# Reordered tail of the last batch: layer-norm statistics, gating and output on the Vector and GpSimd engines

A Trainium2 kernel in raw Bass, reviewed for correctness before it was run.

## The reference

~~~python
import numpy as np
import jax
import jax.numpy as jnp
def _softmax(x, axis=-1):
    return jax.nn.softmax(x, axis=axis)
def _gelu(x):
    return jax.nn.gelu(x, approximate=True)
def _silu(x):
    return jax.nn.silu(x)
def _sigmoid(x):
    return jax.nn.sigmoid(x)
def _layernorm(x, axis=-1, eps=1e-05):
    m = jnp.mean(x, axis=axis, keepdims=True)
    v = jnp.var(x, axis=axis, keepdims=True)
    return (x - m) / jnp.sqrt(v + eps)
def _scatter_add(tgt, idx, src, axis=0):
    return tgt.at[idx].add(src)
def _segment_sum(src, seg, n):
    return jax.ops.segment_sum(src, seg, n)
kernel_name = 'mk_recurrent_d1_jaxref_r4_5c8bf4'
def setup_inputs(seed: int=0):
    np.random.seed(seed)
    _w = jnp.asarray
    def _L0_attn_setup():
        import jax, jax.numpy as jnp
        import numpy as np
        N_EMBD = 256
        BLOCK_SIZE = 512
        B = 8
        LN_EPS = 1e-05
        def _mlp(x, W1, b1, W2, b2):
            h = jax.nn.gelu(x @ W1 + b1, approximate=False)
            return h @ W2 + b2
        key = jax.random.key(seed)
        ks = jax.random.split(key, 14)
        C = N_EMBD
        std = 0.02
        d = {'x': jax.random.normal(ks[0], (B, BLOCK_SIZE, C), dtype=jnp.float32)}
        names = ['q', 'k', 'v']
        i = 1
        for n in names:
            d[f'W1{n}'] = jax.random.normal(ks[i], (C, C), dtype=jnp.float32) * std
            i += 1
            d[f'b1{n}'] = jnp.zeros((C,), dtype=jnp.float32)
            d[f'W2{n}'] = jax.random.normal(ks[i], (C, C), dtype=jnp.float32) * std
            i += 1
            d[f'b2{n}'] = jnp.zeros((C,), dtype=jnp.float32)
        d['ln_w'] = jnp.ones((C,), dtype=jnp.float32)
        d['ln_b'] = jnp.zeros((C,), dtype=jnp.float32)
        return d
    _L0_attn_in = _L0_attn_setup()
    def _L0_ffn_setup():
        import jax, jax.numpy as jnp
        import numpy as np
        EPS = 1e-05
        def _quantize(W):
            gamma = jnp.mean(jnp.abs(W))
            return jnp.clip(jnp.round(W / (gamma + EPS)), -1.0, 1.0)
        key = jax.random.key(seed)
        k_x, k_w1, k_b1, k_w2, k_b2 = jax.random.split(key, 5)
        n_embd = 256
        d_ff = 4 * n_embd
        B, S = (4, 1024)
        bound1 = 1.0 / np.sqrt(n_embd)
        bound2 = 1.0 / np.sqrt(d_ff)
        x = jax.random.normal(k_x, (B, S, n_embd), dtype=jnp.float32)
        W1 = jax.random.uniform(k_w1, (d_ff, n_embd), jnp.float32, -bound1, bound1)
        b1 = jax.random.uniform(k_b1, (d_ff,), jnp.float32, -bound1, bound1)
        W2 = jax.random.uniform(k_w2, (n_embd, d_ff), jnp.float32, -bound2, bound2)
        b2 = jax.random.uniform(k_b2, (n_embd,), jnp.float32, -bound2, bound2)
        return {'x': x, 'W1': W1, 'b1': b1, 'W2': W2, 'b2': b2}
    _L0_ffn_in = _L0_ffn_setup()
    _d = {'L0_attn_x': _L0_attn_in['x'], 'L0_attn_W1q': _L0_attn_in['W1q'], 'L0_attn_b1q': _L0_attn_in['b1q'], 'L0_attn_W2q': _L0_attn_in['W2q'], 'L0_attn_b2q': _L0_attn_in['b2q'], 'L0_attn_W1k': _L0_attn_in['W1k'], 'L0_attn_b1k': _L0_attn_in['b1k'], 'L0_attn_W2k': _L0_attn_in['W2k'], 'L0_attn_b2k': _L0_attn_in['b2k'], 'L0_attn_W1v': _L0_attn_in['W1v'], 'L0_attn_b1v': _L0_attn_in['b1v'], 'L0_attn_W2v': _L0_attn_in['W2v'], 'L0_attn_b2v': _L0_attn_in['b2v'], 'L0_attn_ln_w': _L0_attn_in['ln_w'], 'L0_attn_ln_b': _L0_attn_in['ln_b'], 'L0_ffn_W1': _L0_ffn_in['W1'], 'L0_ffn_b1': _L0_ffn_in['b1'], 'L0_ffn_W2': _L0_ffn_in['W2'], 'L0_ffn_b2': _L0_ffn_in['b2']}
    _x0 = _d['L0_attn_x']
    _d['L0_attn_x'] = jax.random.normal(jax.random.fold_in(jax.random.key(seed), 1), (8, 512, 256), dtype=_x0.dtype)
    del _x0
    return _d
def reference(L0_attn_x, L0_attn_W1q, L0_attn_b1q, L0_attn_W2q, L0_attn_b2q, L0_attn_W1k, L0_attn_b1k, L0_attn_W2k, L0_attn_b2k, L0_attn_W1v, L0_attn_b1v, L0_attn_W2v, L0_attn_b2v, L0_attn_ln_w, L0_attn_ln_b, L0_ffn_W1, L0_ffn_b1, L0_ffn_W2, L0_ffn_b2):
    def _L0_attn_ref(x, W1q, b1q, W2q, b2q, W1k, b1k, W2k, b2k, W1v, b1v, W2v, b2v, ln_w, ln_b):
        import jax, jax.numpy as jnp
        import numpy as np
        N_EMBD = 256
        BLOCK_SIZE = 512
        B = 8
        LN_EPS = 1e-05
        def _mlp(x, W1, b1, W2, b2):
            h = jax.nn.gelu(x @ W1 + b1, approximate=False)
            return h @ W2 + b2
        Bsz, T, C = x.shape
        q = _mlp(x, W1q, b1q, W2q, b2q)
        k = _mlp(x, W1k, b1k, W2k, b2k)
        v = _mlp(x, W1v, b1v, W2v, b2v)
        scale = np.sqrt(N_EMBD * BLOCK_SIZE).astype(np.float32)
        scores = jnp.einsum('bid,bjd->bij', q, k) / scale
        mask = jnp.tril(jnp.ones((T, T), dtype=scores.dtype))
        scores = scores * mask
        out = jnp.einsum('bij,bjd->bid', scores, v)
        mu = jnp.mean(out, axis=-1, keepdims=True)
        var = jnp.mean(jnp.square(out - mu), axis=-1, keepdims=True)
        out = (out - mu) * jax.lax.rsqrt(var + LN_EPS) * ln_w + ln_b
        return out
    def _L0_ffn_ref(x, W1, b1, W2, b2):
        import jax, jax.numpy as jnp
        import numpy as np
        EPS = 1e-05
        def _quantize(W):
            gamma = jnp.mean(jnp.abs(W))
            return jnp.clip(jnp.round(W / (gamma + EPS)), -1.0, 1.0)
        Wq1 = _quantize(W1)
        Wq2 = _quantize(W2)
        h = jax.nn.relu(jnp.einsum('bsd,fd->bsf', x, Wq1) + b1)
        out = jnp.einsum('bsf,df->bsd', h, Wq2) + b2
        return out
    x = L0_attn_x
    xn = _layernorm(x, axis=-1)
    s = _L0_attn_ref(xn, L0_attn_W1q, L0_attn_b1q, L0_attn_W2q, L0_attn_b2q, L0_attn_W1k, L0_attn_b1k, L0_attn_W2k, L0_attn_b2k, L0_attn_W1v, L0_attn_b1v, L0_attn_W2v, L0_attn_b2v, L0_attn_ln_w, L0_attn_ln_b)
    g = _silu(_L0_ffn_ref(xn, L0_ffn_W1, L0_ffn_b1, L0_ffn_W2, L0_ffn_b2))
    x = x + s * g
    return x
_drawn_inputs = setup_inputs
def setup_inputs(seed=0):
    import zlib
    import numpy as np
    out = dict(_drawn_inputs(seed))
    spreads = {'L0_attn_b1q': (0.0, 0.1),
     'L0_attn_b2q': (0.0, 0.1),
     'L0_attn_b1k': (0.0, 0.1),
     'L0_attn_b2k': (0.0, 0.1),
     'L0_attn_b1v': (0.0, 0.1),
     'L0_attn_b2v': (0.0, 0.1),
     'L0_attn_ln_w': (1.0, 0.2),
     'L0_attn_ln_b': (0.0, 0.1)}
    factors = {'L0_ffn_b1': 23.693, 'L0_ffn_b2': 64.0}
    for name, (base, spread) in spreads.items():
        noise = np.random.default_rng([zlib.crc32(name.encode()), seed]).standard_normal(out[name].shape)
        drawn = base * np.exp(spread * noise) if base else spread * noise
        out[name] = jnp.asarray(drawn.astype(out[name].dtype))
    for name, factor in factors.items():
        out[name] = (out[name] * factor).astype(out[name].dtype)
    return out
~~~

## The kernel before

This version passed the check below.

~~~python
import concourse.bass as bass
from concourse import mybir
from contextlib import ExitStack
FP32 = mybir.dt.float32
FP32R = mybir.dt.float32r
ALU = mybir.AluOpType
ACT = mybir.ActivationFunctionType
P = 128
B, T, C = 8, 512, 256
F = 4 * C
TT = T // P
CK = C // P
FT = F // P
EPS = 1e-5
INV_SCALE = 1.0 / float((C * T) ** 0.5)
FULL = (("hi", "hi"), ("lo", "hi"), ("hi", "lo"))
AT_L1, AT_F1, AT_K, AT_V, AT_D, AT_Y0, AT_S, AT_Y1, AT_XT, AT_O = 0, 6, 14, 16, 18, 19, 20, 24, 26, 28
FILLS, BANKS = 32, 8
S_COLS = [T - j * P for j in range(TT)]
S_AT = [sum(S_COLS[:j]) for j in range(TT)]
COL_B1, COL_B2, COL_F1 = 0, 6, 10
ROW_B2V, ROW_F2, ROW_LNW, ROW_LNB = range(4)
WARM_UP = 9
RING = 7
def gated_block(nc, x, w_qkv, w1t, w2t, cols, rows, out):
    ctx = ExitStack()
    with ctx:
        def sb(name, shape, dt=FP32):
            return ctx.enter_context(nc.sbuf_tensor(name, shape, dt))
        def sem(name):
            return ctx.enter_context(nc.semaphore(name))
        ident = sb("ident", [P, P])
        ones = sb("ones", [P, P])
        ones_r = sb("ones_r", [P, P], FP32R)
        causal = sb("causal", [P, P])
        neg_half = sb("neg_half", [P, TT])
        col = sb("col", [P, 18])
        row = sb("row", [P, 4, C])
        w = {"hi": sb("w_hi", [P, 5, CK, C], FP32R), "lo": sb("w_lo", [P, 5, CK, C], FP32R)}
        z_bias = sb("z_bias", [P, CK])
        d_weight = sb("d_weight", [P, CK])
        d_const = sb("d_const", [P, 1])
        w1q = sb("w1q", [P, CK, F], FP32R)
        w2q = sb("w2q", [P, FT, C], FP32R)
        abs_sum = sb("abs_sum", [P, 2])
        thr = sb("thr", [P, 2])
        neg_thr = sb("neg_thr", [P, 2])
        x_all = sb("x_all", [P, B, TT, C])
        xn = sb("xn", [P, TT, C])
        y = sb("y", [P, TT, C])
        gw = sb("gw", [P, TT, C])
        v32 = sb("v32", [P, TT, C])
        v = {"hi": sb("v_hi", [P, TT, C], FP32R), "lo": sb("v_lo", [P, TT, C], FP32R)}
        x_stats = sb("x_stats", [P, TT, 6])
        x_part = sb("x_part", [P, 4, TT])
        x_mean = sb("x_mean", [P, TT])
        x_var = sb("x_var", [P, TT])
        x_rstd = sb("x_rstd", [P, TT])
        o_stats = sb("o_stats", [P, TT, 6])
        o_part = sb("o_part", [P, 4, TT])
        o_mean = sb("o_mean", [P, TT])
        o_var = sb("o_var", [P, TT])
        o_rstd = sb("o_rstd", [P, TT])
        xT = {"hi": sb("xT_hi", [P, CK, T], FP32R), "lo": sb("xT_lo", [P, CK, T], FP32R)}
        act32 = sb("act32", [P, RING, T])
        g = {"hi": sb("g_hi", [P, 6, T], FP32R), "lo": sb("g_lo", [P, 6, T], FP32R)}
        r = {"hi": sb("r_hi", [P, FT, T], FP32R), "lo": sb("r_lo", [P, FT, T], FP32R)}
        z = {"hi": sb("z_hi", [P, CK, T], FP32R), "lo": sb("z_lo", [P, CK, T], FP32R)}
        e32 = sb("e32", [P, T])
        e = {"hi": sb("e_hi", [P, T], FP32R), "lo": sb("e_lo", [P, T], FP32R)}
        d = sb("d", [P, TT])
        s32 = sb("s32", [P, sum(S_COLS)])
        s = {"hi": sb("s_hi", [P, sum(S_COLS)], FP32R), "lo": sb("s_lo", [P, sum(S_COLS)], FP32R)}
        bank = [ctx.enter_context(nc.psum_tensor(f"bank{n}", [P, T], FP32)) for n in range(BANKS)]
        GAMMA = (bank[4][:, 0:1], bank[5][:, 0:1])
        FOLD_Z, FOLD_DW, FOLD_D = bank[7][:, 0:CK], bank[7][:, CK:2 * CK], bank[7][:, 2 * CK:2 * CK + 1]
        RAW1, RAW2 = B - 4, B - 2
        raw1 = x_all[:, RAW1:RAW1 + 2].rearrange("p a t c -> p (a t c)")
        raw2 = x_all[:, RAW2:RAW2 + 2].rearrange("p a t c -> p (a t c)")
        raw_qkv = act32[:, 0:6].rearrange("p n (k c) -> p n k c", k=CK)
        flags = s32[:, 0:F]
        abs_out = r["lo"][:, 0:4].rearrange("p a t -> p (a t)")
        x0_loaded = [sem(f"x0_loaded{h}") for h in range(2)]
        x_loaded, cols_loaded, rows_loaded = sem("x_loaded"), sem("cols_loaded"), sem("rows_loaded")
        qkv_loaded = [sem(f"qkv_loaded{n}") for n in range(6)]
        raw1_loaded, raw2_loaded = sem("raw1_loaded"), sem("raw2_loaded")
        ident_zero, consts_made, causal_filled = sem("ident_zero"), sem("consts_made"), sem("causal_filled")
        ones_rounded = sem("ones_rounded")
        w_hi_made, w_split, w2v_hi_made, w2v_split = (
            sem("w_hi_made"), sem("w_split"), sem("w2v_hi_made"), sem("w2v_split"))
        folded, fold_hi_made, fold_read = sem("folded"), sem("fold_hi_made"), sem("fold_read")
        abs_summed, gamma_summed, thr_made = sem("abs_summed"), sem("gamma_summed"), sem("thr_made")
        flags_made, w1_quantized, w2_quantized = sem("flags_made"), sem("w1_quantized"), sem("w2_quantized")
        x_stats_made, x_var_made, x_rstd_made, xn_made = (
            sem("x_stats_made"), sem("x_var_made"), sem("x_rstd_made"), sem("xn_made"))
        xT_summed, l1_summed, f1_summed, z_summed, d_summed, v_summed, y_summed, s_summed, o_summed = (
            sem(n) for n in ("xT_summed", "l1_summed", "f1_summed", "z_summed", "d_summed", "v_summed", "y_summed",
                             "s_summed", "o_summed"))
        l1_read, f1_read, d_read, v_read, y_read, s_read, o_read = (
            sem(n) for n in ("l1_read", "f1_read", "d_read", "v_read", "y_read", "s_read", "o_read"))
        xT_hi_made, xT_split = sem("xT_hi_made"), sem("xT_split")
        g_split, r_split = sem("g_split"), sem("r_split")
        e_half, e_made, e_hi_made, e_split = sem("e_half"), sem("e_made"), sem("e_hi_made"), sem("e_split")
        z_hi_made, z_split = sem("z_hi_made"), sem("z_split")
        v_hi_made, v_split = sem("v_hi_made"), sem("v_split")
        s_hi_made, s_split = sem("s_hi_made"), sem("s_split")
        silu_made, gw_made, gb_part, gb_made = sem("silu_made"), sem("gw_made"), sem("gb_part"), sem("gb_made")
        o_stats_made, o_var_made, o_rstd_made = sem("o_stats_made"), sem("o_var_made"), sem("o_rstd_made")
        out_made, stored = sem("out_made"), sem("stored")
        o_normalised, o_weighted, gated = sem("o_normalised"), sem("o_weighted"), sem("gated")
        STAGES = ((AT_L1, 6, l1_read, 6, 0), (AT_F1, FT, f1_read, FT, 0), (AT_K, 2, z_split, 2, 0),
                  (AT_V, 2, v_read, 2, 0), (AT_D, 1, d_read, TT, TT - 1), (AT_Y0, 1, y_read, 3, 0),
                  (AT_S, TT, s_read, TT, 0), (AT_Y1, 2, y_read, 3, 1), (AT_XT, CK, xT_split, CK, CK),
                  (AT_O, TT, o_read, TT, 0))
        def reading_of(at):
            for first, fills, read, per_batch, before in STAGES:
                if first <= at < first + fills:
                    return read, per_batch, before + at - first + 1
        block = ctx.enter_context(nc.Block())
        @block.sync
        def _(sp):
            def load_x(b):
                sp.dma_start(x_all[:, b], x[b].rearrange("(t p) c -> p t c", p=P)).then_inc(x_loaded, 16)
            def load_square(n):
                sp.dma_start(raw_qkv[:, n], w_qkv[n].rearrange("(k p) c -> p k c", p=P)).then_inc(qkv_loaded[n], 16)
            sp.dma_start(x_all[:, 0, 0:2], x[0, 0:2 * P].rearrange("(t p) c -> p t c", p=P)).then_inc(x0_loaded[0], 16)
            load_square(3)
            load_square(4)
            load_square(0)
            load_square(1)
            sp.dma_start(raw1.rearrange("p (k f) -> p k f", k=CK),
                         w1t.rearrange("(k p) f -> p k f", p=P)).then_inc(raw1_loaded, 16)
            load_square(2)
            sp.dma_start(raw2.rearrange("p (f c) -> p f c", f=FT),
                         w2t.rearrange("(f p) c -> p f c", p=P)).then_inc(raw2_loaded, 16)
            load_square(5)
            load_x(1)
            def load_up_to(end, start):
                with sp.Fori(start, end) as b:
                    sp.wait_ge(x_loaded, 16 * b - 16)
                    load_x(b)
            load_up_to(RAW1, 2)
            sp.wait_ge(w1_quantized, 2)
            load_up_to(RAW2, RAW1)
            sp.wait_ge(w2_quantized, 2)
            load_up_to(B, RAW2)
            def store(b, t, tiles, ready):
                sp.wait_ge(out_made, ready)
                sp.dma_start(out[b, t * P:(t + tiles) * P].rearrange("(t p) c -> p t c", p=P),
                             x_all[:, b, t:t + tiles]).then_inc(stored, 16)
            with sp.Fori(0, B - 1) as b:
                store(b, 0, 2, 2 * b + 1)
                store(b, 2, 2, 2 * b + 2)
            store(B - 1, 0, 2, 2 * B - 1)
            store(B - 1, 2, 1, 2 * B)
            store(B - 1, 3, 1, 2 * B + 1)
            sp.wait_ge(stored, 16 * (2 * B + 1))
        @block.gpsimd
        def _(pool):
            nc.gpsimd.memset(ident[:], 0.0).then_inc(ident_zero, 1)
            nc.gpsimd.memset(neg_half[:], -0.5).then_inc(consts_made, 1)
            pool.wait_ge(ident_zero, 1)
            nc.gpsimd.affine_select(out=ident[:], in_=ident[:], compare_op=ALU.not_equal, fill=1.0, base=0,
                                    pattern=[[-1, P]], channel_multiplier=1).then_inc(consts_made, 1)
            nc.gpsimd.memset(ones[:], 1.0).then_inc(consts_made, 1)
            nc.gpsimd.memset(causal[:], INV_SCALE).then_inc(causal_filled, 1)
            pool.wait_ge(causal_filled, 1)
            nc.gpsimd.affine_select(out=causal[:], in_=causal[:], compare_op=ALU.is_ge, fill=0.0, base=0,
                                    pattern=[[1, P]], channel_multiplier=-1).then_inc(consts_made, 1)
            def x_rstd_of(b):
                pool.wait_ge(x_var_made, b + 1)
                nc.gpsimd.tensor_tensor(x_rstd[:], x_var[:], neg_half[:], ALU.pow).then_inc(x_rstd_made, 1)
            pool.wait_ge(consts_made, 4)
            x_rstd_of(0)
            pool.wait_ge(qkv_loaded[5], 16)
            nc.gpsimd.tensor_copy(w["hi"][:, 4], raw_qkv[:, 5]).then_inc(w2v_hi_made, 1)
            pool.wait_ge(w2v_hi_made, 1)
            nc.gpsimd.tensor_tensor(w["lo"][:, 4], raw_qkv[:, 5], w["hi"][:, 4].bitcast(FP32),
                                    ALU.subtract).then_inc(w2v_split, 1)
            def batch(i, last=False):
                for m in range(6):
                    pool.wait_ge(l1_read, 6 * i + m + 1)
                    nc.gpsimd.tensor_tensor(g["lo"][:, m], act32[:, m], g["hi"][:, m].bitcast(FP32),
                                            ALU.subtract).then_inc(g_split, 1)
                if not last:
                    x_rstd_of(i + 1)
                pool.wait_ge(v_hi_made, i + 1)
                nc.gpsimd.tensor_tensor(v["lo"][:], v32[:], v["hi"][:].bitcast(FP32),
                                        ALU.subtract).then_inc(v_split, 1)
                def offset(t, tiles, n):
                    part = slice(t, t + tiles)
                    pool.wait_ge(gw_made, 2 * i + n)
                    nc.gpsimd.tensor_tensor(y[:, part], y[:, part], row[:, ROW_LNB:ROW_LNB + 1].broadcast_to((P, tiles, C)),
                                            ALU.mult).then_inc(gb_part, 1)
                    pool.wait_ge(gb_part, 2 * i + n)
                    nc.gpsimd.tensor_tensor(x_all[:, i, part], x_all[:, i, part], y[:, part],
                                            ALU.add).then_inc(gb_made, 1)
                def o_rstd_of(h):
                    half = slice(2 * h, 2 * h + 2)
                    pool.wait_ge(o_var_made, 2 * i + h + 1)
                    nc.gpsimd.tensor_tensor(o_rstd[:, half], o_var[:, half], neg_half[:, half],
                                            ALU.pow).then_inc(o_rstd_made, 1)
                offset(0, 2, 1)
                offset(2, 1 if last else 2, 2)
                o_rstd_of(0)
                o_rstd_of(1)
                if last:
                    pool.wait_ge(o_normalised, 1)
                    nc.gpsimd.tensor_tensor(gw[:, TT - 1], gw[:, TT - 1], row[:, ROW_LNW], ALU.mult).then_inc(o_weighted, 1)
                    pool.wait_ge(o_weighted, 1)
                    nc.gpsimd.tensor_tensor(gw[:, TT - 1], gw[:, TT - 1], row[:, ROW_LNB], ALU.add).then_inc(o_weighted, 1)
            pool.wait_ge(rows_loaded, 16)
            batch(0)
            with pool.Fori(1, B - 1) as i:
                batch(i)
            batch(B - 1, last=True)
        @block.scalar
        def _(act):
            act.dma_start(x_all[:, 0, 2:4], x[0, 2 * P:T].rearrange("(t p) c -> p t c", p=P)).then_inc(x0_loaded[1], 16)
            act.dma_start(col[:], cols).then_inc(cols_loaded, 16)
            def weight_hi(n, raw):
                act.wait_ge(qkv_loaded[raw], 16)
                nc.scalar.copy(w["hi"][:, n], raw_qkv[:, raw]).then_inc(w_hi_made, 1)
            def abs_sum_of(n, raw, loaded):
                act.wait_ge(loaded, 16)
                if n:
                    act.wait_ge(abs_summed, n)
                nc.scalar.activation(abs_out, raw, ACT.Abs, accum_out=abs_sum[:, n:n + 1]).then_inc(abs_summed, 1)
            def xT_hi(b):
                for k in range(CK):
                    act.wait_ge(xT_summed, 2 * b + k + 1)
                    nc.scalar.copy(xT["hi"][:, k], bank[(AT_XT + k) % BANKS][:]).then_inc(xT_hi_made, 1)
            weight_hi(0, 0)
            weight_hi(1, 1)
            act.dma_start(row[:], rows.rearrange("(o r) c -> o r c", o=1).broadcast_to((P, 4, C))).then_inc(rows_loaded, 16)
            xT_hi(0)
            act.wait_ge(folded, 1)
            nc.scalar.copy(w["hi"][:, 3].rearrange("p k c -> p (k c)"), bank[6][:]).then_inc(fold_hi_made, 1)
            abs_sum_of(0, raw1, raw1_loaded)
            weight_hi(2, 2)
            act.wait_ge(cols_loaded, 16)
            def batch(i, first=False, last=False):
                for m in range(6):
                    act.wait_ge(l1_summed, 6 * i + m + 1)
                    if not first:
                        act.wait_ge(r_split, 8 * (i - 1) + m + 3)
                    elif m < 3:
                        act.wait_ge(w_split, m + 1)
                    else:
                        act.wait_ge(*((folded, 2) if m < 5 else (w2v_split, 1)))
                    b1 = col[:, COL_B1 + m:COL_B1 + m + 1]
                    nc.scalar.activation(g["hi"][:, m], bank[(AT_L1 + m) % BANKS][:], ACT.Gelu, bias=b1)
                    nc.scalar.activation(act32[:, m], bank[(AT_L1 + m) % BANKS][:], ACT.Gelu, bias=b1).then_inc(l1_read, 1)
                    if first and m == 2:
                        abs_sum_of(1, raw2, raw2_loaded)
                for f in range(FT):
                    slot = (6 + f) % RING
                    act.wait_ge(f1_summed, 8 * i + f + 1)
                    if first and f == 0:
                        act.wait_ge(abs_summed, 2)
                    if f == 7:
                        act.wait_ge(r_split, 8 * i + 1)
                    elif f > 0:
                        act.wait_ge(g_split, 6 * i + f)
                        if slot == 2:
                            act.wait_ge(e_half, i + 1)
                        elif slot == 3:
                            act.wait_ge(e_made, i + 1)
                    elif not first:
                        act.wait_ge(r_split, 8 * i)
                    b1 = col[:, COL_F1 + f:COL_F1 + f + 1]
                    nc.scalar.activation(r["hi"][:, f], bank[(AT_F1 + f) % BANKS][:], ACT.Relu, bias=b1)
                    nc.scalar.activation(act32[:, slot], bank[(AT_F1 + f) % BANKS][:], ACT.Relu, bias=b1).then_inc(f1_read, 1)
                if first:
                    act.wait_ge(fold_read, 1)
                for k in range(CK):
                    act.wait_ge(z_summed, 2 * i + k + 1)
                    nc.scalar.activation(z["hi"][:, k], bank[(AT_K + k) % BANKS][:], ACT.Identity,
                                         bias=z_bias[:, k:k + 1]).then_inc(z_hi_made, 1)
                act.wait_ge(v_read, 2 * i + 2)
                nc.scalar.copy(v["hi"][:], v32[:]).then_inc(v_hi_made, 1)
                def silu(t, tiles, ready):
                    act.wait_ge(y_read, ready)
                    nc.scalar.activation(y[:, t:t + tiles], y[:, t:t + tiles], ACT.Silu).then_inc(silu_made, 1)
                silu(0, 2, 3 * i + 1)
                for j in range(TT):
                    act.wait_ge(s_read, 4 * i + j + 1)
                    at = slice(S_AT[j], S_AT[j] + S_COLS[j])
                    nc.scalar.copy(s["hi"][:, at], s32[:, at]).then_inc(s_hi_made, 1)
                if not last:
                    xT_hi(i + 1)
                    silu(2, 2, 3 * i + 3)
                else:
                    silu(2, 1, 3 * i + 2)
                    silu(3, 1, 3 * i + 3)
            batch(0, first=True)
            with act.Fori(1, B - 1) as i:
                batch(i)
            batch(B - 1, last=True)
        @block.vector
        def _(dve):
            STEPS = TT + 5
            HALF_STEPS = 2 + 5
            def aggregate(stats, part, mean, var, steps, ready, made, tiles=slice(0, TT)):
                even_mean, even_sq, odd_mean, odd_sq = (stats[:, tiles, n] for n in (1, 2, 4, 5))
                part, mean, var = part[:, :, tiles], mean[:, tiles], var[:, tiles]
                dve.wait_ge(steps, ready)
                nc.vector.tensor_tensor(part[:, 0], even_mean, odd_mean, ALU.add).then_inc(steps, 1)
                nc.vector.tensor_tensor(part[:, 1], even_mean, odd_mean, ALU.subtract).then_inc(steps, 1)
                nc.vector.scalar_tensor_tensor(part[:, 2], even_sq, C * EPS, odd_sq, ALU.add, ALU.add).then_inc(steps, 1)
                dve.wait_ge(steps, ready + 3)
                nc.vector.tensor_scalar(mean, part[:, 0], 0.5, None, ALU.mult).then_inc(steps, 1)
                nc.vector.scalar_tensor_tensor(part[:, 3], part[:, 1], 0.25, part[:, 1], ALU.mult, ALU.mult).then_inc(steps, 1)
                dve.wait_ge(steps, ready + 5)
                nc.vector.scalar_tensor_tensor(var, part[:, 2], 1.0 / C, part[:, 3], ALU.mult, ALU.add).then_inc(made, 1)
            def x_statistics(b, first=False):
                if not first:
                    dve.wait_ge(x_loaded, 16 * b)
                for t in range(TT):
                    if first and t % 2 == 0:
                        dve.wait_ge(x0_loaded[t // 2], 16)
                    nc.vector.bn_stats(x_stats[:, t], x_all[:, b, t]).then_inc(x_stats_made, 1)
                aggregate(x_stats, x_part, x_mean, x_var, x_stats_made, STEPS * b + TT, x_var_made)
            def x_normalise(b):
                dve.wait_ge(x_rstd_made, b + 1)
                for t in range(TT):
                    nc.vector.tensor_scalar(xn[:, t], x_all[:, b, t], x_mean[:, t:t + 1], x_rstd[:, t:t + 1],
                                            ALU.subtract, ALU.mult).then_inc(xn_made, 1)
            def xT_lo(b):
                for k in range(CK):
                    dve.wait_ge(xT_hi_made, 2 * b + k + 1)
                    nc.vector.tensor_tensor(xT["lo"][:, k], bank[(AT_XT + k) % BANKS][:],
                                            xT["hi"][:, k].bitcast(FP32), ALU.subtract).then_inc(xT_split, 1)
            x_statistics(0, first=True)
            x_normalise(0)
            def split_weight(n):
                dve.wait_ge(w_hi_made, n + 1)
                nc.vector.tensor_tensor(w["lo"][:, n], raw_qkv[:, n], w["hi"][:, n].bitcast(FP32),
                                        ALU.subtract).then_inc(w_split, 1)
            split_weight(0)
            split_weight(1)
            xT_lo(0)
            dve.wait_ge(consts_made, 4)
            nc.vector.tensor_copy(ones_r[:], ones[:]).then_inc(ones_rounded, 1)
            def thresholds(n, total):
                dve.wait_ge(gamma_summed, n + 1)
                nc.vector.tensor_scalar(thr[:, n:n + 1], total, 0.5 / (C * F), 0.5 * EPS,
                                        ALU.mult, ALU.add).then_inc(thr_made, 1)
                nc.vector.tensor_scalar(neg_thr[:, n:n + 1], total, -0.5 / (C * F), -0.5 * EPS,
                                        ALU.mult, ALU.add).then_inc(thr_made, 1)
            def quantise(n, raw, quant, done):
                dve.wait_ge(thr_made, 2 * n + 2)
                for h in range(2):
                    part = slice(h * F, (h + 1) * F)
                    if n or h:
                        dve.wait_ge(done if h else w1_quantized, 1 if h else 2)
                    nc.vector.tensor_scalar(flags, raw[:, part], neg_thr[:, n:n + 1], None,
                                            ALU.is_lt).then_inc(flags_made, 1)
                    dve.wait_ge(flags_made, 2 * n + h + 1)
                    nc.vector.scalar_tensor_tensor(quant[:, part], raw[:, part], thr[:, n:n + 1], flags,
                                                   ALU.is_gt, ALU.subtract).then_inc(done, 1)
            dve.wait_ge(fold_hi_made, 1)
            nc.vector.tensor_tensor(w["lo"][:, 3].rearrange("p k c -> p (k c)"), bank[6][:],
                                    w["hi"][:, 3].rearrange("p k c -> p (k c)").bitcast(FP32),
                                    ALU.subtract).then_inc(fold_read, 1)
            split_weight(2)
            thresholds(0, GAMMA[0])
            quantise(0, raw1, w1q[:].rearrange("p a b -> p (a b)"), w1_quantized)
            dve.wait_ge(folded, 2)
            nc.vector.tensor_copy(z_bias[:], FOLD_Z)
            nc.vector.tensor_copy(d_const[:], FOLD_D)
            nc.vector.tensor_copy(d_weight[:], FOLD_DW).then_inc(fold_read, 1)
            dve.wait_ge(rows_loaded, 16)
            dve.wait_ge(cols_loaded, 16)
            def batch(i, first=False, last=False):
                if not last:
                    x_statistics(i + 1)
                dve.wait_ge(l1_read, 6 * i + 3)
                nc.vector.tensor_scalar(e32[:], act32[:, 2], d_weight[:, 0:1], None, ALU.mult).then_inc(e_half, 1)
                dve.wait_ge(l1_read, 6 * i + 4)
                dve.wait_ge(e_half, i + 1)
                nc.vector.scalar_tensor_tensor(e32[:], act32[:, 3], d_weight[:, 1:2], e32[:],
                                               ALU.mult, ALU.add).then_inc(e_made, 1)
                dve.wait_ge(e_made, i + 1)
                nc.vector.tensor_copy(e["hi"][:], e32[:]).then_inc(e_hi_made, 1)
                dve.wait_ge(e_hi_made, i + 1)
                nc.vector.tensor_tensor(e["lo"][:], e32[:], e["hi"][:].bitcast(FP32), ALU.subtract).then_inc(e_split, 1)
                if first:
                    thresholds(1, GAMMA[1])
                    quantise(1, raw2, w2q[:].rearrange("p a b -> p (a b)"), w2_quantized)
                for f in range(FT):
                    dve.wait_ge(f1_read, 8 * i + f + 1)
                    nc.vector.tensor_tensor(r["lo"][:, f], act32[:, (6 + f) % RING], r["hi"][:, f].bitcast(FP32),
                                            ALU.subtract).then_inc(r_split, 1)
                if not last:
                    x_normalise(i + 1)
                for k in range(CK):
                    dve.wait_ge(z_hi_made, 2 * i + k + 1)
                    nc.vector.scalar_tensor_tensor(z["lo"][:, k], bank[(AT_K + k) % BANKS][:], z_bias[:, k:k + 1],
                                                   z["hi"][:, k].bitcast(FP32), ALU.add, ALU.subtract).then_inc(z_split, 1)
                for n in range(2):
                    dve.wait_ge(v_summed, 2 * i + n + 1)
                    nc.vector.tensor_tensor(v32[:, 2 * n:2 * n + 2],
                                            bank[(AT_V + n) % BANKS][:].rearrange("p (t c) -> p t c", t=2),
                                            row[:, ROW_B2V:ROW_B2V + 1].broadcast_to((P, 2, C)),
                                            ALU.add).then_inc(v_read, 1)
                def y_bias(at, t, tiles, ready):
                    dve.wait_ge(y_summed, ready)
                    nc.vector.tensor_tensor(y[:, t:t + tiles],
                                            bank[at % BANKS][:, 0:tiles * C].rearrange("p (t c) -> p t c", t=tiles),
                                            row[:, ROW_F2:ROW_F2 + 1].broadcast_to((P, tiles, C)),
                                            ALU.add).then_inc(y_read, 1)
                def gate(t, tiles, n):
                    part = slice(t, t + tiles)
                    dve.wait_ge(silu_made, 2 * i + n)
                    nc.vector.tensor_tensor(gw[:, part], y[:, part], row[:, ROW_LNW:ROW_LNW + 1].broadcast_to((P, tiles, C)),
                                            ALU.mult).then_inc(gw_made, 1)
                dve.wait_ge(d_summed, i + 1)
                for t in range(TT):
                    at = slice(t * P, (t + 1) * P)
                    nc.vector.scalar_tensor_tensor(e32[:, at], bank[AT_D % BANKS][:, at], d_const[:, 0:1],
                                                   ident[:], ALU.add, ALU.mult, accum_out=d[:, t:t + 1]).then_inc(d_read, 1)
                y_bias(AT_Y0, 0, 2, 3 * i + 1)
                dve.wait_ge(d_read, 4 * i + 4)
                def s_scale(j):
                    dve.wait_ge(s_summed, 4 * i + j + 1)
                    src = bank[(AT_S + j) % BANKS]
                    last_op = nc.vector.scalar_tensor_tensor(s32[:, S_AT[j]:S_AT[j] + P], src[:, 0:P], d[:, j:j + 1],
                                                             causal[:], ALU.add, ALU.mult)
                    if S_COLS[j] > P:
                        last_op = nc.vector.tensor_scalar(s32[:, S_AT[j] + P:S_AT[j] + S_COLS[j]], src[:, P:S_COLS[j]],
                                                          d[:, j:j + 1], INV_SCALE, ALU.add, ALU.mult)
                    last_op.then_inc(s_read, 1)
                def s_lo(j):
                    dve.wait_ge(s_hi_made, 4 * i + j + 1)
                    at = slice(S_AT[j], S_AT[j] + S_COLS[j])
                    nc.vector.tensor_tensor(s["lo"][:, at], s32[:, at], s["hi"][:, at].bitcast(FP32),
                                            ALU.subtract).then_inc(s_split, 1)
                s_scale(0)
                for j in range(1, TT):
                    s_scale(j)
                    s_lo(j - 1)
                s_lo(TT - 1)
                gate(0, 2, 1)
                y_bias(AT_Y1, 2, 1, 3 * i + 2)
                if not last:
                    y_bias(AT_Y1 + 1, 3, 1, 3 * i + 3)
                    xT_lo(i + 1)
                    gate(2, 2, 2)
                else:
                    gate(2, 1, 2)
                def statistics(h):
                    for t in (2 * h, 2 * h + 1):
                        dve.wait_ge(o_summed, 4 * i + t + 1)
                        nc.vector.bn_stats(o_stats[:, t], bank[(AT_O + t) % BANKS][:, 0:C]).then_inc(o_stats_made, 1)
                    aggregate(o_stats, o_part, o_mean, o_var, o_stats_made, HALF_STEPS * (2 * i + h) + 2, o_var_made,
                              slice(2 * h, 2 * h + 2))
                def centre(tiles):
                    for t in tiles:
                        nc.vector.scalar_tensor_tensor(gw[:, t], bank[(AT_O + t) % BANKS][:, 0:C], o_mean[:, t:t + 1],
                                                       gw[:, t], ALU.subtract, ALU.mult).then_inc(o_read, 1)
                def finish(tiles, h):
                    dve.wait_ge(o_rstd_made, 2 * i + h + 1)
                    dve.wait_ge(gb_made, 2 * i + h + 1)
                    dve.wait_ge(o_read, 4 * i + tiles[-1] + 1)
                    for t in tiles:
                        last_op = nc.vector.scalar_tensor_tensor(x_all[:, i, t], gw[:, t], o_rstd[:, t:t + 1],
                                                                 x_all[:, i, t], ALU.mult, ALU.add)
                    last_op.then_inc(out_made, 1)
                statistics(0)
                centre((0, 1))
                statistics(1)
                if not last:
                    centre((2, 3))
                    finish((0, 1), 0)
                    finish((2, 3), 1)
                else:
                    centre((2,))
                    t = TT - 1
                    dve.wait_ge(o_rstd_made, 2 * i + 2)
                    nc.vector.tensor_scalar(gw[:, t], bank[(AT_O + t) % BANKS][:, 0:C], o_mean[:, t:t + 1],
                                            o_rstd[:, t:t + 1], ALU.subtract, ALU.mult).then_inc(o_normalised, 1)
                    finish((0, 1), 0)
                    finish((2,), 1)
                    y_bias(AT_Y1 + 1, t, 1, 3 * i + 3)
                    dve.wait_ge(silu_made, 2 * i + 3)
                    dve.wait_ge(o_weighted, 2)
                    nc.vector.tensor_tensor(y[:, t], y[:, t], gw[:, t], ALU.mult).then_inc(gated, 1)
                    dve.wait_ge(gated, 1)
                    nc.vector.tensor_tensor(x_all[:, i, t], x_all[:, i, t], y[:, t], ALU.add).then_inc(out_made, 1)
            batch(0, first=True)
            with dve.Fori(1, B - 1) as i:
                batch(i)
            batch(B - 1, last=True)
        @block.tensor
        def _(pe):
            def claim(i, at, first=False):
                read, per_batch, count = reading_of((at - BANKS) % FILLS)
                if at >= BANKS:
                    pe.wait_ge(read, per_batch * i + count)
                elif not first:
                    pe.wait_ge(read, per_batch * (i - 1) + count)
                elif read is xT_split:
                    pe.wait_ge(read, count - CK)
                return bank[at % BANKS]
            def transpose_x0():
                for t in range(TT):
                    pe.wait_ge(xn_made, t + 1)
                    for k in range(CK):
                        last = nc.tensor.transpose(bank[(AT_XT + k) % BANKS][:, t * P:(t + 1) * P],
                                                   xn[:, t, k * P:(k + 1) * P], ident[:])
                        if t == TT - 1:
                            last.then_inc(xT_summed, 1)
            def transpose_x(i, b):
                for k in range(CK):
                    dst = claim(i, AT_XT + k)
                    pe.wait_ge(xn_made, 4 * b + 4)
                    for t in range(TT):
                        last = nc.tensor.transpose(dst[:, t * P:(t + 1) * P], xn[:, t, k * P:(k + 1) * P], ident[:])
                    last.then_inc(xT_summed, 1)
            pe.wait_ge(consts_made, 4)
            for _ in range(WARM_UP):
                nc.tensor.matmul(bank[7][:, 0:P], ones[:], ident[:], start=True, stop=True)
            def split_product(dst, pairs, before_low=None):
                for n, (a, b) in enumerate(pairs):
                    if before_low and n == len(pairs) - CK:
                        pe.wait_ge(*before_low)
                    last = nc.tensor.matmul(dst, a, b, start=(n == 0), stop=(n == len(pairs) - 1))
                return last
            w2qT, w2kT = raw_qkv[:, 3], raw_qkv[:, 4]
            b2q, b2k = col[:, COL_B2:COL_B2 + CK], col[:, COL_B2 + CK:COL_B2 + 2 * CK]
            def fold_weights():
                for n in (3, 4):
                    pe.wait_ge(qkv_loaded[n], 16)
                for n in range(CK):
                    last = split_product(bank[6][:, n * C:(n + 1) * C],
                                         [(w2kT[:, k, n * P:(n + 1) * P], w2qT[:, k]) for k in range(CK)])
                last.then_inc(folded, 1)
            def fold_biases():
                pe.wait_ge(cols_loaded, 16)
                for n in range(CK):
                    split_product(FOLD_DW[:, n:n + 1], [(w2kT[:, k, n * P:(n + 1) * P], b2q[:, k:k + 1])
                                                        for k in range(CK)])
                    split_product(FOLD_Z[:, n:n + 1], [(w2qT[:, k, n * P:(n + 1) * P], b2k[:, k:k + 1])
                                                       for k in range(CK)])
                split_product(FOLD_D, [(b2q[:, k:k + 1].broadcast_to((P, P)), b2k[:, k:k + 1])
                                       for k in range(CK)]).then_inc(folded, 1)
            def sum_partitions(n):
                pe.wait_ge(abs_summed, n + 1)
                nc.tensor.matmul(GAMMA[n], ones[:], abs_sum[:, n:n + 1], start=True, stop=True).then_inc(gamma_summed, 1)
            def ffn_out(i, at, tiles):
                dst = claim(i, at)
                for n, t in enumerate(tiles):
                    last = split_product(dst[:, n * C:(n + 1) * C],
                                         [(r[part][:, f, t * P:(t + 1) * P], w2q[:, f])
                                          for part in ("lo", "hi") for f in range(FT)])
                last.then_inc(y_summed, 1)
            def batch(i, first=False, last=False):
                pe.wait_ge(xT_hi_made, 2 * i + 2)
                for m in range(6):
                    if first:
                        pe.wait_ge(w_split, m // 2 + 1)
                    dst = claim(i, AT_L1 + m, first)
                    h = slice((m % 2) * P, (m % 2 + 1) * P)
                    split_product(dst[:], [(w[a][:, m // 2, k, h], xT[b][:, k])
                                           for a, b in FULL for k in range(CK)],
                                  (xT_split, 2 * i + 2) if m == 0 else None).then_inc(l1_summed, 1)
                    if first and m == 1:
                        sum_partitions(0)
                    if first and m == 3:
                        pe.wait_ge(thr_made, 2)
                if first:
                    pe.wait_ge(fold_read, 2)
                    pe.wait_ge(w1_quantized, 2)
                for f in range(FT):
                    if first and f == 4:
                        pe.wait_ge(l1_read, 6)
                        sum_partitions(1)
                    if first and f == 7:
                        pe.wait_ge(thr_made, 4)
                    dst = claim(i, AT_F1 + f, first)
                    split_product(dst[:], [(w1q[:, k, f * P:(f + 1) * P], xT[part][:, k])
                                           for part in ("lo", "hi") for k in range(CK)]).then_inc(f1_summed, 1)
                pe.wait_ge(g_split, 6 * i + 4)
                for n in range(CK):
                    dst = claim(i, AT_K + n)
                    h = slice(n * P, (n + 1) * P)
                    split_product(dst[:], [(w[a][:, 3, k, h], g[b][:, 2 + k])
                                           for a, b in FULL for k in range(CK)]).then_inc(z_summed, 1)
                pe.wait_ge(g_split, 6 * i + 6)
                if first:
                    pe.wait_ge(w2v_split, 1)
                for n in range(2):
                    dst = claim(i, AT_V + n)
                    for t in (2 * n, 2 * n + 1):
                        done = split_product(dst[:, (t % 2) * C:(t % 2 + 1) * C],
                                             [(g[a][:, 4 + k, t * P:(t + 1) * P], w[b][:, 4, k])
                                              for a, b in FULL for k in range(CK)])
                    done.then_inc(v_summed, 1)
                if first:
                    pe.wait_ge(ones_rounded, 1)
                pe.wait_ge(e_split, i + 1)
                split_product(claim(i, AT_D)[:], [(ones_r[:], e[part][:]) for part in ("lo", "hi")]).then_inc(d_summed, 1)
                pe.wait_ge(r_split, 8 * i + 8)
                if first:
                    pe.wait_ge(w2_quantized, 2)
                ffn_out(i, AT_Y0, (0, 1))
                pe.wait_ge(z_split, 2 * i + 2)
                for j in range(TT):
                    dst = claim(i, AT_S + j)
                    split_product(dst[:, 0:S_COLS[j]], [(z[a][:, k, j * P:(j + 1) * P], g[b][:, k, j * P:T])
                                                        for a, b in FULL for k in range(CK)]).then_inc(s_summed, 1)
                ffn_out(i, AT_Y1, (2,))
                if not last:
                    ffn_out(i, AT_Y1 + 1, (3,))
                    transpose_x(i, i + 1)
                pe.wait_ge(v_split, i + 1)
                for t in range(TT):
                    pe.wait_ge(s_split, 4 * i + t + 1)
                    dst = claim(i, AT_O + t)
                    split_product(dst[:, 0:C], [(s[a][:, S_AT[j] + (t - j) * P:S_AT[j] + (t - j + 1) * P], v[b][:, j])
                                                for a, b in FULL for j in range(t + 1)]).then_inc(o_summed, 1)
                if last:
                    ffn_out(i, AT_Y1 + 1, (3,))
            fold_weights()
            transpose_x0()
            fold_biases()
            batch(0, first=True)
            with pe.Fori(1, B - 1) as i:
                batch(i)
            batch(B - 1, last=True)
def kernel(**inputs):
    import numpy as np
    import concourse.bacc as bacc
    from concourse.bass_utils import run_bass_kernel_spmd
    def by_partition(name):
        return np.asarray(inputs[name]).reshape(-1, P).T
    arrays = {"x": np.ascontiguousarray(inputs["L0_attn_x"])}
    for name in ("W1q", "W1k", "W1v", "W2v"):
        arrays[name] = np.ascontiguousarray(inputs["L0_attn_" + name])
    for name in ("W2q", "W2k"):
        arrays[name] = np.ascontiguousarray(np.asarray(inputs["L0_attn_" + name]).T)
    arrays["w1t"] = np.ascontiguousarray(np.asarray(inputs["L0_ffn_W1"]).T)
    arrays["w2t"] = np.ascontiguousarray(np.asarray(inputs["L0_ffn_W2"]).T)
    arrays["cols"] = np.ascontiguousarray(np.concatenate(
        [by_partition(n) for n in ("L0_attn_b1q", "L0_attn_b1k", "L0_attn_b1v", "L0_attn_b2q", "L0_attn_b2k",
                                   "L0_ffn_b1")], axis=1))
    arrays["rows"] = np.ascontiguousarray(np.stack(
        [np.asarray(inputs[n]) for n in ("L0_attn_b2v", "L0_ffn_b2", "L0_attn_ln_w", "L0_attn_ln_b")]))
    nc = bacc.Bacc("TRN2", target_bir_lowering=False, num_devices=1, dynamic_dma_scratch_size=1024)
    aps = {n: nc.dram_tensor(f"in_{n}", a.shape, FP32, kind="ExternalInput").ap() for n, a in arrays.items()}
    out = nc.dram_tensor("out", (B, T, C), FP32, kind="ExternalOutput").ap()
    gated_block(nc, aps["x"], [aps[n] for n in ("W1q", "W1k", "W1v", "W2q", "W2k", "W2v")],
                aps["w1t"], aps["w2t"], aps["cols"], aps["rows"], out)
    result = run_bass_kernel_spmd(nc, [{f"in_{n}": a for n, a in arrays.items()}], core_ids=[0])
    return result.results[0]["out"]
~~~

## The change

The last batch used to treat its fourth row tile by a separate path, which normalised on the Vector engine, applied the layer-norm weight and bias on GpSimd, and multiplied by the gate at the end. The rewrite gives that tile the same `gate`, `offset`, `centre` and `finish` steps as every other tile. It also aggregates the statistics of all four tiles at once, so that the last batch needs one reciprocal square root in place of two. The Vector work is interleaved so that the late feed-forward tile is awaited only after other work is done, and three semaphores disappear.

~~~diff
--- before.py
+++ after.py
@@ -106,9 +106,8 @@
         s_hi_made, s_split = sem("s_hi_made"), sem("s_split")
         silu_made, gw_made, gb_part, gb_made = sem("silu_made"), sem("gw_made"), sem("gb_part"), sem("gb_made")
         o_stats_made, o_var_made, o_rstd_made = sem("o_stats_made"), sem("o_var_made"), sem("o_rstd_made")
         out_made, stored = sem("out_made"), sem("stored")
-        o_normalised, o_weighted, gated = sem("o_normalised"), sem("o_weighted"), sem("gated")
         STAGES = ((AT_L1, 6, l1_read, 6, 0), (AT_F1, FT, f1_read, FT, 0), (AT_K, 2, z_split, 2, 0),
                   (AT_V, 2, v_read, 2, 0), (AT_D, 1, d_read, TT, TT - 1), (AT_Y0, 1, y_read, 3, 0),
                   (AT_S, TT, s_read, TT, 0), (AT_Y1, 2, y_read, 3, 1), (AT_XT, CK, xT_split, CK, CK),
                   (AT_O, TT, o_read, TT, 0))
@@ -194,22 +193,21 @@
                                             ALU.mult).then_inc(gb_part, 1)
                     pool.wait_ge(gb_part, 2 * i + n)
                     nc.gpsimd.tensor_tensor(x_all[:, i, part], x_all[:, i, part], y[:, part],
                                             ALU.add).then_inc(gb_made, 1)
-                def o_rstd_of(h):
-                    half = slice(2 * h, 2 * h + 2)
-                    pool.wait_ge(o_var_made, 2 * i + h + 1)
-                    nc.gpsimd.tensor_tensor(o_rstd[:, half], o_var[:, half], neg_half[:, half],
+                def o_rstd_of(tiles, n):
+                    pool.wait_ge(o_var_made, 2 * i + n)
+                    nc.gpsimd.tensor_tensor(o_rstd[:, tiles], o_var[:, tiles], neg_half[:, tiles],
                                             ALU.pow).then_inc(o_rstd_made, 1)
                 offset(0, 2, 1)
-                offset(2, 1 if last else 2, 2)
-                o_rstd_of(0)
-                o_rstd_of(1)
-                if last:
-                    pool.wait_ge(o_normalised, 1)
-                    nc.gpsimd.tensor_tensor(gw[:, TT - 1], gw[:, TT - 1], row[:, ROW_LNW], ALU.mult).then_inc(o_weighted, 1)
-                    pool.wait_ge(o_weighted, 1)
-                    nc.gpsimd.tensor_tensor(gw[:, TT - 1], gw[:, TT - 1], row[:, ROW_LNB], ALU.add).then_inc(o_weighted, 1)
+                if not last:
+                    offset(2, 2, 2)
+                    o_rstd_of(slice(0, 2), 1)
+                    o_rstd_of(slice(2, TT), 2)
+                else:
+                    o_rstd_of(slice(0, TT), 1)
+                    offset(2, 1, 2)
+                    offset(3, 1, 3)
             pool.wait_ge(rows_loaded, 16)
             batch(0)
             with pool.Fori(1, B - 1) as i:
                 batch(i)
@@ -442,53 +440,51 @@
                     s_lo(j - 1)
                 s_lo(TT - 1)
                 gate(0, 2, 1)
                 y_bias(AT_Y1, 2, 1, 3 * i + 2)
-                if not last:
-                    y_bias(AT_Y1 + 1, 3, 1, 3 * i + 3)
-                    xT_lo(i + 1)
-                    gate(2, 2, 2)
-                else:
-                    gate(2, 1, 2)
-                def statistics(h):
-                    for t in (2 * h, 2 * h + 1):
-                        dve.wait_ge(o_summed, 4 * i + t + 1)
-                        nc.vector.bn_stats(o_stats[:, t], bank[(AT_O + t) % BANKS][:, 0:C]).then_inc(o_stats_made, 1)
-                    aggregate(o_stats, o_part, o_mean, o_var, o_stats_made, HALF_STEPS * (2 * i + h) + 2, o_var_made,
-                              slice(2 * h, 2 * h + 2))
+                def bn_stats(t):
+                    dve.wait_ge(o_summed, 4 * i + t + 1)
+                    nc.vector.bn_stats(o_stats[:, t], bank[(AT_O + t) % BANKS][:, 0:C]).then_inc(o_stats_made, 1)
                 def centre(tiles):
                     for t in tiles:
                         nc.vector.scalar_tensor_tensor(gw[:, t], bank[(AT_O + t) % BANKS][:, 0:C], o_mean[:, t:t + 1],
                                                        gw[:, t], ALU.subtract, ALU.mult).then_inc(o_read, 1)
-                def finish(tiles, h):
-                    dve.wait_ge(o_rstd_made, 2 * i + h + 1)
-                    dve.wait_ge(gb_made, 2 * i + h + 1)
+                def finish(tiles, rstd, offset):
+                    dve.wait_ge(o_rstd_made, 2 * i + rstd)
+                    dve.wait_ge(gb_made, 2 * i + offset)
                     dve.wait_ge(o_read, 4 * i + tiles[-1] + 1)
                     for t in tiles:
                         last_op = nc.vector.scalar_tensor_tensor(x_all[:, i, t], gw[:, t], o_rstd[:, t:t + 1],
                                                                  x_all[:, i, t], ALU.mult, ALU.add)
                     last_op.then_inc(out_made, 1)
-                statistics(0)
-                centre((0, 1))
-                statistics(1)
                 if not last:
-                    centre((2, 3))
-                    finish((0, 1), 0)
-                    finish((2, 3), 1)
+                    y_bias(AT_Y1 + 1, 3, 1, 3 * i + 3)
+                    xT_lo(i + 1)
+                    gate(2, 2, 2)
+                    for h in range(2):
+                        bn_stats(2 * h)
+                        bn_stats(2 * h + 1)
+                        aggregate(o_stats, o_part, o_mean, o_var, o_stats_made, HALF_STEPS * (2 * i + h) + 2,
+                                  o_var_made, slice(2 * h, 2 * h + 2))
+                        centre((2 * h, 2 * h + 1))
+                    finish((0, 1), 1, 1)
+                    finish((2, 3), 2, 2)
                 else:
+                    bn_stats(0)
+                    bn_stats(1)
+                    gate(2, 1, 2)
+                    bn_stats(2)
+                    bn_stats(3)
+                    aggregate(o_stats, o_part, o_mean, o_var, o_stats_made, HALF_STEPS * 2 * i + TT, o_var_made)
+                    centre((0, 1))
+                    y_bias(AT_Y1 + 1, 3, 1, 3 * i + 3)
                     centre((2,))
-                    t = TT - 1
-                    dve.wait_ge(o_rstd_made, 2 * i + 2)
-                    nc.vector.tensor_scalar(gw[:, t], bank[(AT_O + t) % BANKS][:, 0:C], o_mean[:, t:t + 1],
-                                            o_rstd[:, t:t + 1], ALU.subtract, ALU.mult).then_inc(o_normalised, 1)
-                    finish((0, 1), 0)
-                    finish((2,), 1)
-                    y_bias(AT_Y1 + 1, t, 1, 3 * i + 3)
-                    dve.wait_ge(silu_made, 2 * i + 3)
-                    dve.wait_ge(o_weighted, 2)
-                    nc.vector.tensor_tensor(y[:, t], y[:, t], gw[:, t], ALU.mult).then_inc(gated, 1)
-                    dve.wait_ge(gated, 1)
-                    nc.vector.tensor_tensor(x_all[:, i, t], x_all[:, i, t], y[:, t], ALU.add).then_inc(out_made, 1)
+                    finish((0, 1), 1, 1)
+                    gate(3, 1, 3)
+                    dve.wait_ge(gw_made, 2 * i + 3)
+                    centre((3,))
+                    finish((2,), 1, 2)
+                    finish((3,), 1, 3)
             batch(0, first=True)
             with dve.Fori(1, B - 1) as i:
                 batch(i)
             batch(B - 1, last=True)
~~~

## The check

The check is the build for the chip, then a run in the instruction-level simulator with its race detector on. The run must end, and the outputs must be finite and agree with the reference within bounds. The ways it can end:

A. it passes
B. a data race: two accesses to the same memory (SBUF, PSUM or DRAM) that nothing orders, a PSUM bank conflict among them
C. a semaphore race: a wait that different increments can meet, or an increment or clear that is not ordered with a wait and can change what the wait sees
D. deadlock or hang: instructions wait on each other for ever, whether the build finds the cycle, the simulator stops, or the run times out
E. NaN or inf turns up in an output or on the way
F. wrong values: finite, but they differ from the reference by more than the check allows
G. a read of memory that was never written or still holds another tile's data, or an access out of bounds
H. the build refuses the kernel: no space, an operand or instruction that the hardware rules do not allow, or a check of the builder such as low-precision accumulation
I. the chip stops the program with an error

## The review, before the run

Batches 0 to 6 come first. The `for h in range(2)` loop issues the same sequence as before: two `bn_stats`, an aggregate at `HALF_STEPS * (2 * i + h) + 2`, then `centre`. `finish((0, 1), 1, 1)` and `finish((2, 3), 2, 2)` wait for the old values. On GpSimd, `o_rstd_of(slice(0, 2), 1)` and `o_rstd_of(slice(2, TT), 2)` also match the old code. Only the last batch, i = 7, is new.

**Semaphore counts, i = 7**
- `o_stats_made`: each earlier batch adds 2 × (2 + 5) = 14, so 98 in all. Four `bn_stats` bring it to 102, which equals `HALF_STEPS * 2 * i + TT`. The inner waits at +3 and +5 follow from that.
- `o_var_made` goes from 14 to 15, and GpSimd waits for 15. `o_rstd_made` goes from 14 to 15, and all three `finish` calls wait for 15.
- `gw_made` reaches 15, 16, 17 from gates 0–1, 2 and 3. The offsets wait for 15, 16, 17.
- `gb_part` and `gb_made` reach 15, 16, 17, and `finish` waits for the same values in that order.
- `silu_made` reaches 15, 16, 17. `y_read` reaches 22, 23, 24, which are the values ScalarE waits for.
- `o_read` goes from 28 to 32. The `finish` waits are 30, 31 and 32.
- `out_made` reaches 15, 16, 17, matching the stores at `2 * B - 1`, `2 * B`, `2 * B + 1`.
- Each of these semaphores has one incrementing engine, which works in program order. No wait can be met by the wrong increment.

**Deadlock**
- `bn_stats(0)` and `bn_stats(1)` now precede `gate(2, 1, 2)`. They need `o_summed` from TensorE, which needs `s_split` and `v_split`, both finished without the gate.
- GpSimd takes offset 0–1, then the rstd, then offsets 2 and 3. The aggregate needs nothing from GpSimd beyond `v_split`.
- `y_bias(AT_Y1 + 1, 3, 1, ...)` waits for TensorE's final `ffn_out`. Fill 25 claims bank 1 through `v_read >= 2i + 2`, long satisfied.
- `finish((0, 1), 1, 1)` precedes `gate(3, 1, 3)`. It needs only the first offset and the rstd, and neither depends on gate 3.

**SBUF ordering**
- `gw`, tiles 0–2: the gates come before `bn_stats(3)`. The aggregate waits for 102, which includes that instruction, so the in-order engine has finished the gates before `centre`.
- `gw`, tile 3: the gate is late and no statistics wait follows it. `dve.wait_ge(gw_made, 2 * i + 3)` covers `centre((3,))` explicitly. GpSimd no longer touches `gw`.
- `o_mean`: written before the wait at `ready + 5`, so `centre` sees it.
- `o_var` and `o_rstd` reuse: batch 6's `finish` waited for its second rstd before batch 7 rewrites `o_var`. GpSimd rewrites `o_rstd` only after `o_var_made` 15, which follows those `finish` reads on the Vector queue.
- `y`, tile 3: Vector bias, `silu`, gate and offset are chained by `y_read`, `silu_made` and `gw_made`. Batch 6's offset was awaited through `gb_made`. GpSimd's concurrent work on tiles 0–2 uses disjoint slices.
- `x_all`: GpSimd adds first, `finish` waits for `gb_made`, and the store waits for `out_made`.

**PSUM**
Output tiles use banks 4–7 and the late feed-forward tile uses bank 1. Each is read after `o_summed` or `y_summed`, and no later fill reuses it. TensorE's write of bank 1 can overlap Vector reads of banks 4–7, which the Trainium skill's PSUM page permits because the banks differ.

**Build and numerics**
No use of the three removed semaphores remains. `aggregate` with its default slice is already used for x, and one-tile broadcasts already existed. Tile 3 now computes x + y·lnb + (o − mean)·y·lnw·rstd, the formula used elsewhere.

The place deserving least trust is tile 3's gate-to-centre chain, followed by the single aggregate's count. The explicit wait closes the first and 98 + 4 = 102 closes the second.

A 93%, B 3%, C 1%, D 1%, E 0.3%, F 0.7%, G 0.3%, H 0.5%, I 0.2%

Forecast: A

## The result

The version passed the check.

## Why

The new order runs only in the last batch, i = 7. Batches 0 to 6 issue the same instructions as before with the same wait values.

**The single aggregate.** Seven earlier batches each add 14 to `o_stats_made`, giving 98. Four `bn_stats` make 102, which is `HALF_STEPS * 2 * i + TT`. The waits at `ready + 3` and `ready + 5` then count the aggregate's own steps. A start count of `+ 2`, left over from the half-batch form, would be met at 100. The aggregate could then start while the last two `bn_stats` were still unordered with its reads.

**Tile 3 of `gw`.** The other gates precede `bn_stats(3)`, and the aggregate waits for that instruction's increment on an in-order engine. `gate(3, 1, 3)` comes after the aggregate, so it has no such cover. The line that closes it is `dve.wait_ge(gw_made, 2 * i + 3)`, met at 17 by that gate alone. Without it, `centre((3,))` would read `gw[:, 3]` directly behind its write with nothing between them. The Trainium skill's page "VectorE: DVE Perf Modes" says program order on that engine does not make such a read safe.

**GpSimd against Vector order.** In Vector code `finish((0, 1), 1, 1)` stands before `gate(3, 1, 3)`. In GpSimd code `o_rstd_of(slice(0, TT), 1)` stands before `offset(3, 1, 3)`. The first `finish` needs `o_rstd_made` at 15 and `gb_made` at 15, and GpSimd reaches both before it waits for the third gate. Had `offset(3, 1, 3)` been placed ahead of the rstd, it would wait for a gate queued behind a `finish` that itself waits for the rstd. That would be a deadlock (not run).

**One rstd for four tiles.** The last batch raises `o_var_made` and `o_rstd_made` by one only, from 14 to 15. All three last-batch `finish` calls pass `1` as `rstd`. Keeping a `2` for tiles 2 or 3 would wait for 16, which no instruction supplies.

**Old values in `o_var`, `o_rstd` and `y`.** Batch 6's `finish` calls waited for both rstds and both offsets, so GpSimd had finished with `o_var` and `y`. The new `o_rstd` write waits for `o_var_made` at 15, which lies behind batch 6's reads in the Vector queue.

**The output.** `offset` adds y·ln_b into `x_all`, `finish` waits for `gb_made`, and the stores wait for `out_made` at 15, 16 and 17. Against the `finish` writes, each GpSimd or store access to `x_all` in the last batch's tail is on a disjoint tile or is ordered by one of these counts. Tile 3 uses the formula of the other tiles, so only rounding order changes.

**PSUM.** The late `ffn_out` writes bank 1, while the output tiles sit in banks 4 to 7. Its claim needs `v_read` at 16, reached earlier in the batch.

The pass shows that the run ended, that the race detector found nothing and that the values were within bounds. It does not show how near any margin was, nor whether the reordering saves time. The failures described for the slips are reasoned from the code; none was run.

## On a chip

A simulator pass does not show how the real engines time the new overlap, nor whether the last batch is faster; nothing shown measures either. ScalarE's activations are table fits that are not fp32-exact, as the Trainium skill's page "ScalarE: Activation LUTs" says (it gives measured errors for exp and sqrt). Nothing shown settles the accuracy of GpSimd's `pow` on a chip.

## The review in hindsight

The forecast was right. The deciding step was working i = 7 through with numbers: "98 + 4 = 102" for the aggregate, 15 for the single rstd, and 15, 16, 17 for gates, offsets and stores. The second was noticing that tile 3's gate has no statistics wait after it: "the gate is late and no statistics wait follows it". It then named the line that covers it.

The deadlock check listed the right facts: GpSimd's order, and that `finish((0, 1), 1, 1)` needs neither the third gate nor its offset. It did not say that the rstd's place ahead of `offset(3, 1, 3)` is what the schedule depends on, which is worth stating because swapping those two lines would hang. This is an omission of emphasis, not a wrong step.

## What to carry to other kernels

When one trip of a pipeline is rescheduled, recount every semaphore that trip touches from the totals left by earlier trips, above all where two increments became one. When an instruction moves past the wait that used to cover it, find the new wait that covers it, even on the same engine. Where two engines wait on each other several times, write both queues in code order and check that each wait's supplier stands ahead of anything that depends on the waiter.
